# A change to a kernel

A Trainium2 kernel in raw Bass. Each change is traced through the code before it is run; then its result is given, and at the end why.

## The inputs

From the reference program:

~~~python
kernel_name = 'mk_decoder_preln_d2_seqx_r4_2c236e'
~~~

The reference program's inputs, by name, type and shape:

~~~text
x: float32 [2, 1024, 256]
ctx_768: float32 [2, 64, 192]
mask_BxS2_bk0: bool [2, 64]
L0_attn_ln1_g: float32 [256]
L0_attn_ln1_b: float32 [256]
L0_attn_wq: float32 [256, 256]
L0_attn_wk: float32 [256, 256]
L0_attn_wv: float32 [256, 256]
L0_attn_wo: float32 [256, 256]
L0_attn_bo: float32 [256]
L0_attn_ln2_g: float32 [256]
L0_attn_ln2_b: float32 [256]
L0_attn_w_ff1: float32 [256, 1024]
L0_attn_b_ff1: float32 [1024]
L0_attn_w_ff2: float32 [1024, 256]
L0_attn_b_ff2: float32 [256]
L0_attn_w_d: float32 [256, 256]
L0_attn_b_d: float32 [256]
L0_xattn_ln_x_g: float32 [192]
L0_xattn_ln_x_b: float32 [192]
L0_xattn_ln_l_g: float32 [256]
L0_xattn_ln_l_b: float32 [256]
L0_xattn_qn_g: float32 [64]
L0_xattn_kn_g: float32 [64]
L0_xattn_Wq: float32 [256, 256]
L0_xattn_Wkv: float32 [512, 192]
L0_xattn_Wlkv: float32 [512, 256]
L0_xattn_Wo: float32 [256, 256]
L0_xattn_bo: float32 [256]
L0_ffn_wf: float32 [256, 256]
L0_ffn_uf: float32 [256, 256]
L0_ffn_bf: float32 [256]
L0_ffn_wi: float32 [256, 256]
L0_ffn_ui: float32 [256, 256]
L0_ffn_bi: float32 [256]
L0_ffn_wc: float32 [256, 256]
L0_ffn_uc: float32 [256, 256]
L0_ffn_bc: float32 [256]
L0_ffn_wo: float32 [256, 256]
L0_ffn_uo: float32 [256, 256]
L0_ffn_bo: float32 [256]
L0_ffn_in_c: float32 [256]
L1_attn_Wqkv: float32 [16, 256, 48]
L1_attn_bqkv: float32 [16, 48]
L1_attn_Wout: float32 [256, 256]
L1_attn_bout: float32 [256]
L1_xattn_wq: float32 [256, 256]
L1_xattn_bq: float32 [256]
L1_xattn_wk: float32 [192, 256]
L1_xattn_bk: float32 [256]
L1_xattn_wv: float32 [192, 256]
L1_xattn_bv: float32 [256]
L1_xattn_wo: float32 [256, 256]
L1_xattn_bo: float32 [256]
L1_ffn_router_w: float32 [256, 8]
L1_ffn_w0_kernel: float32 [8, 256, 1368]
L1_ffn_w1_kernel: float32 [8, 256, 1368]
L1_ffn_wo_kernel: float32 [8, 1368, 256]
~~~

## The kernel

This version passes the check below. Parts that the changes do not touch are left out, as marked.

~~~python
from contextlib import ExitStack
import concourse.bass as bass
from concourse import mybir
F32 = mybir.dt.float32
BF16 = mybir.dt.bfloat16
F32R = mybir.dt.float32r
U8 = mybir.dt.uint8
ALU = mybir.AluOpType
ACT = mybir.ActivationFunctionType
AX = mybir.AxisListType.X
P = 128
B, S, D = 2, 1024, 256
# ... lines 13 to 440 left out
def cross_attention_layer(nc, c):
    H, DH = 4, 64
# ... lines 443 to 448 left out
    with ExitStack() as ctx:
# ... lines 450 to 571 left out
        with nc.Fori(0, B) as b:
# ... lines 573 to 589 left out
            with nc.Block() as block:
                def rest_of(engine, t, high, rest, first, done):
                    for n in range(4):
# ... lines 593 to 595 left out
                        engine.tensor_tensor(rest[at], t[at], high[at].bitcast(F32), ALU.subtract).then_inc(done.sem)
# ... lines 597 to 601 left out
                def _(pe):
                    for name, base, first, done in (("x_wq", 0, 0, s["q_proj"]), ("x_wlkv", 4, 0, s["k_proj"])):
                        for m in range(FT):
                            for j in range(NCH):
# ... lines 606 to 608 left out
                                mm.then_inc(done.sem)
# ... lines 610 to 701 left out
                def _(act):
                    for n in range(8):
                        m, j = (n % 4) // 2, n % 2
                        done = s["q_proj"] if n < 4 else s["k_proj"]
                        act.wait_ge(*done(n % 4 + 1))
# ... lines 707 to 709 left out
                    for f, ready, done in ((ACT.Ln, s["ms_max"], s["ms_log"]), (ACT.Exp, s["ms_log"], s["inv"])):
                        for n in range(8):
# ... lines 712 to 714 left out
                            act.activation(half, half, f, scale=1.0 if f == ACT.Ln else -0.5).then_inc(done.sem)
# ... lines 716 to 855 left out
                                    pe.matmul(c.bank(n % 8), c.w(w, k, m * P, P), xn_all[:, k, bass.ds(b * S + j * CH, CH)],
                                              start=(k == 0), stop=False)
                                for k in range(FT):
                                    mm = pe.matmul(c.bank(n % 8), c.w(u, k, m * P, P), cell[:, k, j * CH:(j + 1) * CH],
                                                   start=False, stop=(k == 1))
                                mm.then_inc(s["gate_in"].sem)
                                n += 1
                @block.scalar
                def _(act):
                    n = 0
                    for j in range(NCH):
                        for m in range(FT):
                            for i, (_, _, bias) in enumerate(GATES):
                                act.wait_ge(*s["gate_in"](n + 1))
                                act.activation(gates[i][:, m, j * CH:(j + 1) * CH], c.bank(n % 8),
                                               ACT.Tanh if i == 2 else ACT.Sigmoid, bias=c.v(bias, m)).then_inc(s["gate"].sem)
                                n += 1
                @block.vector
                def _(dve):
                    f, i, g = gates
                    for j in range(NCH):
                        dve.wait_ge(*s["gate"](NG * FT * (j + 1)))
                        for m in range(FT):
                            at = lambda t: t[:, m, j * CH:(j + 1) * CH]
                            n = FT * j + m + 1
                            dve.tensor_tensor(at(fed), at(i), at(g), ALU.mult).then_inc(s["fed"].sem)
                            dve.tensor_tensor(at(cell), at(f), at(cell), ALU.mult).then_inc(s["kept"].sem)
                            dve.wait_ge(*s["fed"](n))
                            dve.wait_ge(*s["kept"](n))
                            dve.tensor_tensor(at(cell), at(cell), at(fed), ALU.add).then_inc(s["cell"].sem)
        with nc.Fori(0, B) as b:
            set_round(b, s2)
            with nc.Block() as block:
                @block.tensor
                def _(pe):
                    for m in range(FT):
                        for j in range(NCH):
                            for k in range(FT):
                                pe.matmul(c.bank(2 * m + j), c.w("f_wo", k, m * P, P), xn_all[:, k, bass.ds(b * S + j * CH, CH)],
                                          start=(k == 0), stop=False)
                            for k in range(FT):
                                mm = pe.matmul(c.bank(2 * m + j), c.w("f_uo", k, m * P, P), cell[:, k, j * CH:(j + 1) * CH],
                                               start=False, stop=(k == 1))
                            mm.then_inc(s2["o_done"].sem)
                @block.scalar
                def _(act):
                    for n in range(FT * NCH):
                        act.wait_ge(*s2["o_done"](n + 1))
                        m, j = divmod(n, NCH)
                        act.activation(fed[:, m, j * CH:(j + 1) * CH], c.bank(n), ACT.Tanh, bias=c.v("f_bo", m)).then_inc(s2["tanh"].sem)
                @block.vector
                def _(dve):
                    for n in range(FT * NCH):
                        dve.wait_ge(*s2["tanh"](n + 1))
                        m, j = divmod(n, NCH)
                        xs = c.xT[:, m, bass.ds(b * S + j * CH, CH)]
                        dve.tensor_tensor(xs, xs, fed[:, m, j * CH:(j + 1) * CH], ALU.add).then_inc(s2["x_done"].sem)
        clear_signals(nc, ln, s, s2, also=[first])
Q_PART = (0, 0, 0, 1, 1, 2)
K_PART = (0, 1, 2, 0, 1, 0)
QUAD = 4
def score_pieces():
    out = []
    for qi in range(TT):
        for half, first in enumerate(range(0, (qi + 1) * P, CH)):
            n = min(CH, (qi + 1) * P - first)
            per = min(QUAD, CH // n)
            out += [(qi, first, n, list(range(h, h + per)), half) for h in range(0, QUAD, per)]
    return out
def causal_attention_layer(nc, c):
    H, DH = 16, 16
    SCALE = DH ** -0.5
    QUADS = H // QUAD
    STEPS = B * QUADS
    HALVES = 2 * STEPS
    ROWS, SHIFT = len(Q_PART) * DH, 2
    LOADS = 2 * len(Q_PART) * 16
    PAD = 32
    RING = 16
    SCORES, TILES = 3, 4
# ... lines 936 to 942 stand in the diff
    width = lambda ki, half: (half + 1) * CH - max(ki * P, half * CH)
    pairs_upto = lambda hs: 6 * (hs // 2) + (2 if hs % 2 == 0 else 6)
    first_group = lambda hs: 2 * pairs_upto(hs - 1) if hs else 0
    def pieces_upto(hs):
# ... lines 947 to 963 stand in the diff
    assert upto[-1] == NPC * STEPS
    order = []
    for slot in range(-1, QUAD * len(groups)):
        for p in range(upto[slot] if slot >= 0 else 0, upto[slot + 1]):
            order.append(("piece", p))
            if turned_after(p) is not None:
                order.append(("shift", turned_after(p)))
        if slot >= 0:
            (hs, ki), x = groups[slot // QUAD], slot % QUAD
            if hs >= 1 and ki == 3 and x == 1:
                order.append(("out", hs - 1))
            if hs == 2 * QUADS + 1 and ki in (0, 2):
                order.append(("turn" if ki == 0 else "project", 0, x))
    order += [("out", HALVES - 1)] + [("turn", B - 1, x) for x in range(4)] + [("project", B - 1, x) for x in range(4)]
    nth = {what: n for n, what in enumerate(order)}
    with ExitStack() as ctx:
        norm_s = signals(nc, ctx, "bn", norm_signals())
        pr = signals(nc, ctx, "bp", dict(q_proj=4, k_proj=4, v_proj=4, q_raw=4, k_raw=4, v_copied=4))
        s = signals(nc, ctx, "b", dict(part=0, rest=0, last_part=0, stored=0, later_part=0, later_stored=0, ones=0, masks=0, k_ones=0,
                                       loaded0=0, loaded1=0, loaded2=0, shifted0=0, shifted1=0, made=0, read=0,
                                       max_step=0, parts=0, scored=0, expd=0, av=0, out_copied=0, inv=0))
        set_round(0, s)
        loaded = [s["loaded0"], s["loaded1"], s["loaded2"]]
        shifted = [s["shifted0"], s["shifted1"]]
        sb = lambda name, shape, dt=F32: ctx.enter_context(nc.sbuf_tensor(name, shape, dt))
        ident16 = sb("b_ident16", [P, P], BF16)
        future = sb("b_future", [P, P], BF16)
        past = sb("b_past", [P, P], BF16)
        q_parts = sb("b_q_parts", [P, 3, FT, S], BF16)
        k_parts = sb("b_k_parts", [P, 3, FT, S], BF16)
        q_stack = sb("b_q_stack", [P, 2, QUAD, S], BF16)
        k_stack = sb("b_k_stack", [P, 2, QUAD, S], BF16)
        mx = sb("b_mx", [P, 2, TT, QUAD])
        shift = sb("b_shift", [P, 2, 4, SHIFT * QUAD], BF16)
        stage = sb("b_stage", [SHIFT * QUAD, 2, CH], BF16)
        inv = sb("b_inv", [P, 2, 4, QUAD])
        q_dram = nc.dram_tensor("b_q_dram", (B, 3, D, S), BF16, kind="Internal").ap()
        k_dram = nc.dram_tensor("b_k_dram", (B, 3, D, S), BF16, kind="Internal").ap()
        xn_all = c.spent_weights()
        first = FT * T
        v_aug = c.weights[:, first:first + B * TT * H * PAD].rearrange("p (t h n) -> p t h n", t=B * TT, h=H)
        after = first + B * TT * H * PAD
        assert after + FT * S == c.mats["b_wq"][0] + FT * D
        spare = c.weights[:, 0:first].bitcast(BF16).rearrange("p (a h n) -> p a h n", a=2, h=QUAD)
        qs = [q_stack[:, 0], q_stack[:, 1], spare[:, 0]]
        ks = [k_stack[:, 0], k_stack[:, 1], spare[:, 1]]
        probs = [c.arena[:, i * CH:(i + 1) * CH] for i in range(RING)]
        o, ot = c.slot(4), c.slot(5)
        o_t = o.rearrange("p a n -> p (a n)").rearrange("p (t n) -> p t n", t=TT)
        heads_out = c.ln[:].rearrange("p a n -> p (a n)")[:, 0:CH]
        raw_of = ((c.slot(0), c.slot(1)),
                  (c.weights[:, after:after + FT * S].rearrange("p (m t) -> p m t", m=FT), c.slot(5)))
        norm_both(nc, c, norm_s, xn_all)
        score = lambda slot: c.bank(slot % SCORES)
        out_tile = c.bank(SCORES)
        ring_bank = lambda what: c.bank(SCORES + 1 + nth[what] % TILES)
        with nc.Block() as block:
            @block.sync
            def _(sync):
                def loads(n):
                    b, quad = divmod(n, QUADS)
                    a = n % 3
                    if n == 2:
                        pr["v_proj"].round = 1
                        sync.wait_ge(*pr["v_proj"](4))
                    if n >= 3:
                        sync.wait_ge(*s["scored"](QUAD * first_group(2 * (n - 2))))
                    by_head = lambda ap: ap.rearrange("(h d) n -> d h n", d=DH)
                    rows = slice(quad * QUAD * DH, (quad + 1) * QUAD * DH)
                    for r in range(len(Q_PART)):
                        sync.dma_start(qs[a][r * DH:(r + 1) * DH], by_head(q_dram[b, Q_PART[r], rows, :]))\
                            .then_inc(loaded[a].sem, 16)
                        sync.dma_start(ks[a][r * DH:(r + 1) * DH], by_head(k_dram[b, K_PART[r], rows, :]))\
                            .then_inc(loaded[a].sem, 16)
                def store(b, n, i, done):
                    dram, parts = ((q_dram, q_parts), (k_dram, k_parts))[n]
                    sync.dma_start(dram[b, i].rearrange("(m p) n -> p m n", p=P), parts[:, i, :, :]).then_inc(done.sem, 16)
                def keep_shift(hs):
                    _, _, half = part_of(hs)
                    sync.wait_ge(*s["read"](nth["shift", hs] + 1))
                    for i in range(SHIFT):
                        sync.dma_start(qs[hs // 2 % 3][ROWS + i:ROWS + i + 1, :, half * CH:(half + 1) * CH],
                                       stage[i * QUAD:(i + 1) * QUAD, hs % 2, :]).then_inc(shifted[hs % 2].sem, 16)
                for i in range(3):
                    for n in range(2):
                        sync.wait_ge(*(s["part"](2 * i + n + 1) if i < 2 else s["last_part"](n + 1)))
                        store(0, n, i, s["stored"])
                sync.wait_ge(*s["stored"](6 * 16))
                loads(0)
                loads(1)
                keep_shift(0)
                loads(2)
                for hs in range(1, HALVES):
                    keep_shift(hs)
                    if hs == 3:
                        for n in range(2):
# ... lines 1060 to 1069 stand in the diff
                pool.tensor_copy(ident16[:], c.ident[:])
                pool.memset(future[:], 0.0)
                pool.memset(past[:], 0.0).then_inc(s["masks"].sem)
                pool.wait_ge(*s["masks"](1))
                pool.affine_select(out=future[:], in_=future[:], compare_op=ALU.is_ge, fill=NEG, base=0,
                                   pattern=[[-1, P]], channel_multiplier=1)
                pool.affine_select(out=past[:], in_=past[:], compare_op=ALU.is_ge, fill=NEG, base=0,
                                   pattern=[[1, P]], channel_multiplier=-1).then_inc(s["masks"].sem)
                pool.wait_ge(*s["masks"](2))
                pool.memset(k_stack[ROWS:ROWS + SHIFT, :, :, :], 1.0).then_inc(s["k_ones"].sem)
                pr["v_proj"].round = pr["q_raw"].round = pr["k_raw"].round = 1
                pool.wait_ge(*pr["v_proj"](4))
                pool.wait_ge(*s["k_ones"](1))
                pool.memset(ks[2][ROWS:ROWS + SHIFT], 1.0).then_inc(s["k_ones"].sem)
                pool.wait_ge(*s["stored"](6 * 16))
                pool.wait_ge(*s["k_ones"](2))
                for n, (raw, parts, ready) in enumerate(((raw_of[1][0], q_parts, pr["q_raw"]), (raw_of[1][1], k_parts, pr["k_raw"]))):
                    pool.wait_ge(*ready(4))
                    pool.tensor_copy(parts[:, 0, :, :], raw).then_inc(s["later_part"].sem)
                    pool.wait_ge(*s["later_part"](4 * n + 1))
                    pool.tensor_tensor(raw, raw, parts[:, 0, :, :], ALU.subtract).then_inc(s["later_part"].sem)
                    pool.wait_ge(*s["later_part"](4 * n + 2))
                    pool.tensor_copy(parts[:, 1, :, :], raw).then_inc(s["later_part"].sem)
                    pool.wait_ge(*s["later_part"](4 * n + 3))
                    pool.tensor_tensor(parts[:, 2, :, :], raw, parts[:, 1, :, :], ALU.subtract).then_inc(s["later_part"].sem)
            @block.tensor
            def _(pe):
                for b in range(B):
                    set_round(b, pr)
                    xn = lambda k, first, n: xn_all[:, k, b * S + first:b * S + first + n]
                    for name, base, done in (("b_wq", 0, pr["q_proj"]), ("b_wk", 4, pr["k_proj"])):
                        for n in range(4):
                            m, j = divmod(n, NCH)
                            if b:
                                pe.wait_ge(*pr["k_raw" if base else "v_copied"](n + 1 - 4))
                            for k in range(FT):
                                mm = pe.matmul(c.bank(base + n), c.w(name, k, m * P, P), xn(k, j * CH, CH),
                                               start=(k == 0), stop=(k == 1))
                            mm.then_inc(done.sem)
                    for t2 in range(4):
                        pe.wait_ge(*pr["q_raw"](t2 + 1))
                        for t in (0, 1):
                            for k in range(FT):
                                mm = pe.matmul(c.bank(t2)[:, t * D:(t + 1) * D], xn(k, (2 * t2 + t) * P, P),
                                               c.w("b_wv", k, 0, D), start=(k == 0), stop=(k == 1))
                        mm.then_inc(pr["v_proj"].sem)
                def tile(what):
                    n = nth[what]
                    if n >= TILES:
                        pe.wait_ge(*s["read"](n - TILES + 1))
                    return ring_bank(what)
                def piece(p):
                    n, i = divmod(p, NPC)
                    qi, first, keys, heads, _ = pieces[i]
                    if i == 0:
                        pe.wait_ge(*loaded[n % 3](LOADS * (n // 3 + 1)))
                    bank = tile(("piece", p))
                    diagonal = first + keys == (qi + 1) * P
                    for x, h in enumerate(heads):
                        mm = pe.matmul(bank[:, x * keys:(x + 1) * keys], qs[n % 3][0:ROWS, h, qi * P:(qi + 1) * P],
                                       ks[n % 3][0:ROWS, h, first:first + keys], start=True, stop=not diagonal)
                        if diagonal:
                            mm = pe.matmul(bank[:, (x + 1) * keys - P:(x + 1) * keys], ident16[:], future[:], start=False, stop=True)
                    mm.then_inc(s["made"].sem)
                def turn_shift(hs):
                    rows = tile(("shift", hs))[0:SHIFT * QUAD, :].bitcast(BF16)
                    pe.wait_ge(*s["parts"](hs + 1))
                    for t in range(4):
                        mm = pe.transpose(rows[:, t * P:(t + 1) * P], shift[:, hs % 2, t, :], ident16[:])
                    mm.then_inc(s["made"].sem)
                def scores(slot):
                    (hs, ki), h = groups[slot // QUAD], slot % QUAD
                    a, half = hs // 2 % 3, hs % 2
                    if ki == 0 and h == 0:
                        pe.wait_ge(*shifted[hs % 2](SHIFT * 16 * (hs // 2 + 1)))
                    if slot >= SCORES:
                        pe.wait_ge(*s["expd"](slot - SCORES + 1))
                    q0, n = max(ki * P, half * CH), width(ki, half)
                    diagonal = ki >= 4 * half
                    mm = pe.matmul(score(slot)[:, 0:n], ks[a][0:ROWS + SHIFT, h, ki * P:(ki + 1) * P],
# ... lines 1150 to 1172 left out
                def turn_batch(b, x):
                    m, half = divmod(x, 2)
                    bank = tile(("turn", b, x))
                    pe.wait_ge(*s["read"](nth["out", 2 * QUADS * (b + 1) - 1] + 1))
# ... lines 1177 to 1195 left out
                more_pieces(0, upto[0])
                for slot in range(QUAD * len(groups)):
                    (hs, ki), x = groups[slot // QUAD], slot % QUAD
                    scores(slot)
                    more_pieces(upto[slot], upto[slot + 1])
# ... lines 1201 to 1204 left out
                    if hs == 2 * QUADS + 1 and ki == 0:
                        turn_batch(0, x)
                    if hs == 2 * QUADS + 1 and ki == 2:
# ... lines 1208 to 1215 left out
            def _(act):
                for b in range(B):
                    set_round(b, pr)
                    for t, bias, ready, done, base in ((raw_of[b][0], "b_bq", pr["q_proj"], pr["q_raw"], 0),
                                                       (raw_of[b][1], "b_bk", pr["k_proj"], pr["k_raw"], 4)):
                        for n in range(4):
                            m, j = divmod(n, NCH)
                            act.wait_ge(*ready(n + 1))
                            act.activation(t[:, m, j * CH:(j + 1) * CH], c.bank(base + n), ACT.Identity, bias=c.v(bias, m))\
                               .then_inc(done.sem)
# ... lines 1226 to 1252 left out
            def _(dve):
# ... lines 1254 to 1271 left out
                def reduce(p):
                    qi, _, keys, heads, part = pieces[p % NPC]
# ... lines 1274 to 1277 left out
                def split_shift(hs):
                    half = hs % 2
                    of = mx[:, 0, 4 * half:4 * half + 4, :]
                    done = 3 * (hs // 2) + half
                    dve.wait_ge(*s["read"](nth["piece", pieces_upto(hs) - 1] + 1))
                    if half:
                        dve.tensor_tensor(of, of, mx[:, 1, 4:TT, :], ALU.max).then_inc(s["max_step"].sem)
                        dve.wait_ge(*s["max_step"](done + 1))
                    part = lambda i: shift[:, hs % 2, :, i * QUAD:(i + 1) * QUAD]
                    dve.tensor_scalar(part(0), of, -1.0, None, ALU.mult).then_inc(s["max_step"].sem)
                    dve.wait_ge(*s["max_step"](done + 1 + half))
# ... lines 1289 to 1312 left out
                def more_pieces(first, last):
                    for p in range(first, last):
                        reduce(p)
                        for hs in range(HALVES):
                            if p == pieces_upto(hs) - 1:
# ... lines 1318 to 1320 left out
                more_pieces(0, upto[0])
                for slot in range(QUAD * len(groups)):
                    (hs, ki), x = groups[slot // QUAD], slot % QUAD
                    more_pieces(upto[slot], upto[slot + 1])
                    if hs >= 1 and ki == 3 and x == 1:
                        norm(hs - 1)
                    if hs == 2 * QUADS + 1 and ki == 0:
                        add_bias(0, x)
                    if hs == 2 * QUADS + 1 and ki == 2:
# ... lines 1330 to 1336 left out
def context_attention_layer(nc, c):
    H, DH = 16, 16
# ... lines 1339 to 1561 left out
def expert_layer(nc, c):
# ... lines 1563 to 1568 left out
    with ExitStack() as ctx:
# ... lines 1570 to 1588 left out
        before = sb("m_before", [P, P])
# ... lines 1590 to 1650 left out
        def prepare(dve, ex, done, sig):
# ... lines 1652 to 1655 left out
            def step(f):
                def go():
                    n[0] += 1
                    f().then_inc(sig.sem)
                    dve.wait_ge(*sig(5 * done + n[0]))
# ... lines 1661 to 1767 left out
        def expert_round(rd, load):
            with nc.Block() as block:
# ... lines 1770 to 1786 left out
                def _(pe):
# ... lines 1788 to 1794 left out
                    for i in range(2):
# ... lines 1796 to 1812 left out
                        for h in range(HT):
                            n = HT * i + h
                            for w, base, free, done in ((0, 0, e["gelu"], e["w0_done"]), (1, 2, e["hidden"], e["w1_done"])):
# ... lines 1816 to 1823 left out
                                mm.then_inc(done.sem)
# ... lines 1825 to 1995 left out
~~~

## The check

Each version is built for the chip and then run in the instruction-level simulator with its race detector on. The run must end, and the outputs must be finite and agree with the reference within bounds. A version can fail by a data race, a semaphore race, a deadlock, NaN or inf, wrong values, a read of memory that it has not written, or a refusal by the build. The simulator fills memory that was never written with NaN and refuses most reads of bytes that still belong to an earlier tile.

## Change 1, to the kernel above

~~~diff
--- before.py
+++ after.py
@@ -936,7 +936,7 @@
     pieces = score_pieces()
     NPC = len(pieces)
     NPC_0 = sum(qi < 4 for qi, *_ in pieces)
-    LATER = 3
+    LATER = 6
     def part_of(hs):
         return hs // 2 // QUADS, hs // 2 % QUADS, hs % 2
     groups = [(hs, ki) for hs in range(HALVES) for ki in range(4 * (hs % 2) + 4)]
@@ -947,17 +947,17 @@
         return NPC * (hs // 2) + (NPC_0 if hs % 2 == 0 else NPC)
     def turned_after(p):
         for hs in range(HALVES):
-            if p == min(pieces_upto(hs) + LATER, NPC * STEPS) - 1:
+            if p == min(pieces_upto(hs) + (LATER if hs else 1), NPC * STEPS) - 1:
                 return hs
         return None
     def count_pieces():
         size = [len(heads) * n / CH for _, _, n, heads, _ in pieces] * STEPS
         sums = [sum(size[:i + 1]) for i in range(len(size))]
-        upto, done = [pieces_upto(0) + LATER], 0.0
+        upto, done = [pieces_upto(0) + 1], 0.0
         for hs, ki in groups:
             for x in range(QUAD):
                 done += width(ki, hs % 2) / CH
-                aim = 12 + 3 * done if done < 11 else done + 34
+                aim = 11 + 3 * done if done < 12 else done + 36
                 upto.append(max(upto[-1], sum(a <= aim for a in sums)))
         return upto
     upto = count_pieces()
@@ -1060,10 +1060,10 @@
                             sync.wait_ge(*s["later_part"](4 * (n + 1)))
                             for i in range(3):
                                 store(1, n, i, s["later_stored"])
-                    if hs % 2 == 1 and hs // 2 + 3 <= STEPS - 1 and hs >= 1:
-                        if hs // 2 + 3 == QUADS:
+                    if hs % 2 == 1 and 3 <= hs // 2 + 2 < STEPS:
+                        if hs // 2 + 2 == QUADS:
                             sync.wait_ge(*s["later_stored"](6 * 16))
-                        loads(hs // 2 + 3)
+                        loads(hs // 2 + 2)
             @block.gpsimd
             def _(pool):
                 pool.memset(v_aug, 1.0).then_inc(s["ones"].sem)
~~~

### Trace

1. Hunks in order.
- `LATER` goes 3 → 6. It sets the piece index after which a shift is turned, and so the order of the ring tiles.
- `turned_after` uses `LATER` for hs ≥ 1 and 1 for hs = 0.
- `count_pieces` starts at `pieces_upto(0) + 1`, and `aim` becomes `11 + 3*done` below 12, else `done + 36`. This moves `upto`, `order`, `nth` and the `ring_bank` assignment.
- On sync, `loads(3..7)` are issued after `keep_shift(3,5,7,9,11)` instead of after `keep_shift(1,3,5,7,9)`. The buffers are `qs[n%3]` and `ks[n%3]`, the semaphores `loaded*`, `scored` and `later_stored`.

2. Piece table. The code implies P = 128, CH = 512 and TT = 8 (two halves cover S = 1024).
- qi 0: one piece of 4 heads, size 1.
- qi 1: n = 256, per = 2, two pieces of size 1.
- qi 2: n = 384, per = 1, four pieces of size 0.75.
- qi 3: four of size 1. So `NPC_0` = 11, with size 10.
- qi 4: 4 + 1 pieces, size 5.
- qi 5: 4 + 2 pieces, size 6.
- qi 6: four of 1 and four of 0.75, size 7.
- qi 7: eight of 1, size 8.
- `NPC` = 38 with size 36; with STEPS = 8 there are 304 pieces in all.

3. Slot table. Half 0 has ki 0..3 with widths 512, 384, 256, 128, four heads each, so `done` grows by 4 + 3 + 2 + 1 = 10 over slots 0..15. Half 1 has widths 512 five times, then 384, 256, 128: 6.5 × 4 = 26 over 32 slots. A step is 48 slots and 36 units. At the end `done` = 288 and `aim` = 324, so `upto[-1]` = 304 and the assert holds.

4. Moved loads: can `loads(n)` overwrite a live buffer? It waits `scored(QUAD * first_group(2*(n-2)))`. For n = 3, `first_group(2)` = 2 * `pairs_upto(1)` = 12, so the wait is for 48, every score of step 0. For n = 7, `first_group(10)` = 60, so 240, every score of steps 0..4. Buffer n % 3 was last used by step n - 3, so reuse is ordered. All of n = 3..7 are still issued exactly once: hs 3, 5, 7, 9, 11.

5. Do batch 1 loads still follow their stores? `hs // 2 + 2 == QUADS` holds at hs = 5, just before `loads(4)`, and waits `later_stored(96)`. The six stores are issued at hs == 3, earlier on the same queue. The full count of 96 means all six have landed, as the Trainium skill's page on DMA (Bandwidth & Descriptors) states for full increments. This closes.

6. Can the later position of `loads(n)` form a cycle in the steady state? `loads(3)` follows `keep_shift(3)`, whose shift is turned after piece 76 + 6 - 1 = 81, while step 3 pieces start at 114. `loads(4)` follows `keep_shift(5)`, turned after piece 119, while step 4 starts at 152. `loads(7)` follows `keep_shift(11)`, turned after 228 + 5 = 233, while step 7 starts at 266. Each turn precedes the pieces that need the load, so the loads alone add no cycle.

7. First shift. `turned_after(p) == 0` at p = 11 + 1 - 1 = 11, and `upto[0]` = 12, so pieces 0..11 and shift 0 are issued by `more_pieces(0, upto[0])` before `scores(0)`. The wait `shifted[0](32)` can be met.

8. Second shift: is it turned before `scores(16)`? `turned_after` gives hs = 1 at p = min(38 + 6, 304) - 1 = 43. The tensor loop runs `scores(slot)` and then `more_pieces(upto[slot], upto[slot + 1])`, so before `scores(16)` only pieces below `upto[16]` are issued.
- `upto[16]` is appended after slot 15, with `done` = 10. This is below 12, so `aim` = 11 + 30 = 41.
- Cumulative sizes: piece 37 → 36; 38 → 37; 39 → 38; 40 → 39; 41 → 39.75; 42 → 40.5; 43 → 41.25.
- Forty-three sums are ≤ 41, so `upto[16]` = 43 and the last piece issued is 42.
- All sizes are multiples of a quarter and exact in floating point, so rounding does not rescue piece 43.

9. Does the same count agree with the passing version? There LATER = 3 turns shift 1 after piece 40, and `aim` = 12 + 30 = 42. Piece 43 has sum 41.25 and piece 44 has 42.0, so `upto[16]` = 45 and piece 40 is well inside. The model agrees with a passing kernel; the change moved the turn three pieces later and the limit two pieces earlier.

10. What happens at slot 16? `groups[4]` is (1, 0), h = 0, so `if ki == 0 and h == 0` runs `pe.wait_ge(*shifted[1](SHIFT * 16 * 1))`, a wait for 32. The only increments visible for `shifted1` come from `keep_shift` with odd hs. On sync, `keep_shift(1)` first does `sync.wait_ge(*s["read"](nth["shift", 1] + 1))`. In `order`, `("shift", 1)` follows `("piece", 43)`, which falls in the range of slot 16, `upto[16]`..`upto[17]`. The tile for this shift is made by `turn_shift(1)` on the tensor queue, placed after `scores(16)`. The lines of the tensor `more_pieces` are left out, but it cannot issue piece 43 from a range ending at 43, and `order`/`nth` are built from the same ranges.

11. Can another engine supply the read? Vector `reduce` and the copy into `stage` read tiles that the tensor queue must first mark with `made`. Vector's `more_pieces` may run ahead at slot 16, but it needs piece 43, which tensor has not issued. So `read` stays below `nth["shift", 1] + 1`, sync stays in `keep_shift(1)`, `shifted1` stays 0 and tensor stays at slot 16. The cycle is closed on every schedule.

12. Later shifts, briefly. hs = 2 turns after piece 54, and `upto[48]` counts sums ≤ 72, i.e. 76 pieces: in time. hs = 3 turns after 81, and `upto[64]` has `aim` = 82, i.e. 87 pieces: in time. Only hs = 1, in the ramp, misses.

13. Weighing. The moved loads are ordered and batch 1 still waits for its stores. The certain fault is the turn of shift 1, one piece beyond what is issued before `scores(16)`. Tensor waits for a DMA that waits for a transpose queued behind the same tensor wait. The forecast is a deadlock in the first step's second half, before any output is written.

Verdict before the run: it deadlocks (chance of passing: 3 in 100).

### Result

The version deadlocked.

~~~text
DeadlockException: Deadlock detected!
simulate(): machine quiescent with 17 timeline(s) still parked — deadlock:
  core 0 I-4598: parked on SemWait { wait: SyncWait { sync_type: semaphore, id: 149, ant_name: Some("b_read"), wait_mode: sem_ge_imm, wait_value: Some(46), wait_reg: None }, receive_overhead_ns: 0 }
  core 0 I-5041: parked on SemWait { wait: SyncWait { sync_type: semaphore, id: 151, ant_name: Some("b_shifted1"), wait_mode: sem_ge_imm, wait_value: Some(32), wait_reg: None }, receive_overhead_ns: 12 }
  core 0 I-7617: parked on SemWait { wait: SyncWait { sync_type: semaphore, id: 146, ant_name: Some("b_scored"), wait_mode: sem_ge_imm, wait_value: Some(17), wait_reg: None }, receive_overhead_ns: 4 }
  core 0 I-8893: parked on SemWait { wait: SyncWait { sync_type: semaphore, id: 150, ant_name: Some("b_made"), wait_mode: sem_ge_imm, wait_value: Some(45), wait_reg: None }, receive_overhead_ns: 7 }
[cut]
~~~

## Trying a fix

Step 8 found it. `b_read` 46 is `keep_shift(1)`: 44 pieces and shift 0 put shift 1 at `nth` 45. `b_shifted1` 32 is step 10's tensor wait. The cut message also shows `b_made` 45, piece 43. `aim` must reach 41.25 by `upto[16]`; restoring 12 keeps `LATER = 6`.

~~~diff
--- before.py
+++ after.py
@@ -958,5 +958,5 @@
             for x in range(QUAD):
                 done += width(ki, hs % 2) / CH
-                aim = 11 + 3 * done if done < 12 else done + 36
+                aim = 12 + 3 * done if done < 12 else done + 36
                 upto.append(max(upto[-1], sum(a <= aim for a in sums)))
         return upto
~~~

With 12, `upto[15]` has `done` 9.75 and `aim` 41.25, so piece 43 and shift 1 are issued in slot 14, before `scores(16)`. `upto[16]` is 45. The ramp still rises, from 45 at `done` 11 to 48 at 12, and the final count stays 304. Later shifts keep their slack. The remaining risk is a wait in left-out vector or tensor lines that the first deadlock hid; the printed orders agree, so a pass is likely. Chance of passing: 88 in 100.

The patched version passed the check.

The pass confirms that shift 1 now precedes `scores(16)` and that the printed and left-out waits allow the new order. It does not test the moved loads alone, and the patched version was not run on a chip. The patch cures the fault. It gives up the change's 11 in the ramp, keeping the limit of 12 and `done + 36`. `LATER = 5` would also put the turn inside, after piece 42.

## Why change 1 failed

The rule comes from the code: each queue runs in order, so a shift has to be turned in a range that the tensor loop finishes before the score that waits for its DMA. Before the change, `LATER = 3` turned shift 1 after piece 40, and `upto[16]` was 45. A chip would hang too, since the same waits on the same queues cannot be met.

The trace in hindsight. Steps 8 and 10 decided it and hold: `upto[16]` = 43 against a turn after piece 43. The message settles the order that step 10 inferred. Steps 10 and 11 leaned on left-out lines, the tensor `more_pieces` and the copy into `stage`. Step 13's "before any output is written" is not shown by the message. The moved loads cleared in steps 4 to 6 stay in the patched version, which passed with them.

To carry over. When a change delays a producer's place in a hand-built issue order or retunes how far ahead work is issued, compute both indices at every consumer in the ramp, here for `scores(16)` `upto[16]` against the piece after which shift 1 is turned, and not only in the steady state.
